# A change to a kernel

A Trainium2 kernel in raw Bass. Each change is traced through the code before it is run; then its result is given, and at the end why.

## The inputs

From the reference program:

~~~python
kernel_name = 'mk_hybrid_d2_jaxref_r8_af8f7c'
~~~

The reference program's inputs, by name, type and shape:

~~~text
L0_attn_a_x: float32 [4, 1024, 128]
L0_attn_a_W_in: float32 [512, 128]
L0_attn_a_conv_w: float32 [256, 4]
L0_attn_a_conv_b: float32 [256]
L0_attn_a_W_xproj: float32 [33, 256]
L0_attn_a_A_log: float32 [16]
L0_attn_a_D_param: float32 [256]
L0_attn_a_W_out: float32 [128, 256]
L0_attn_b_qkv_weight: float32 [384, 128]
L0_attn_b_proj_weight: float32 [128, 128]
L0_attn_b_proj_bias: float32 [128]
L0_ffn_router_W: float32 [128, 15]
L0_ffn_router_b: float32 [15]
L0_ffn_sW1: float32 [128, 128]
L0_ffn_sb1: float32 [128]
L0_ffn_sW2: float32 [128, 128]
L0_ffn_sb2: float32 [128]
L0_ffn_eW1: float32 [15, 128, 128]
L0_ffn_eb1: float32 [15, 128]
L0_ffn_eW2: float32 [15, 128, 128]
L0_ffn_eb2: float32 [15, 128]
L1_attn_a_Wq: float32 [128, 128]
L1_attn_a_Wk: float32 [128, 128]
L1_attn_a_Wv: float32 [128, 128]
L1_attn_a_Wbeta: float32 [64, 128]
L1_attn_a_bbeta: float32 [64]
L1_attn_a_Wmix: float32 [64, 128]
L1_attn_a_bmix: float32 [64]
L1_attn_a_Wout: float32 [128, 128]
L1_attn_a_bout: float32 [128]
L1_attn_a_ln_g: float32 [128]
L1_attn_a_ln_b: float32 [128]
L1_attn_b_W_qkv: float32 [384, 128]
L1_attn_b_b_qkv: float32 [384]
L1_attn_b_W_o: float32 [128, 128]
L1_attn_b_b_o: float32 [128]
L1_ffn_router_W: float32 [128, 15]
L1_ffn_router_b: float32 [15]
L1_ffn_sW1: float32 [128, 128]
L1_ffn_sb1: float32 [128]
L1_ffn_sW2: float32 [128, 128]
L1_ffn_sb2: float32 [128]
L1_ffn_eW1: float32 [15, 128, 128]
L1_ffn_eb1: float32 [15, 128]
L1_ffn_eW2: float32 [15, 128, 128]
L1_ffn_eb2: float32 [15, 128]
~~~

## The kernel

This version passes the check below. Parts that the changes do not touch are left out, as marked.

~~~python
from contextlib import ExitStack
import numpy as np
import concourse.bass as bass
from concourse import mybir
P = 128
BATCH, SEQ = 4, 1024
TILES = BATCH * SEQ // P
TPB = SEQ // P
GT = 4
BLK = GT * P
BLOCKS = TILES // GT
LN_EPS = 1e-5
F32 = mybir.dt.float32
# ... lines 14 to 18 left out
AX = mybir.AxisListType
class Chain:
    def __init__(self, eng, sem, base=0):
        self.eng, self.sem, self.base, self.n = eng, sem, base, 0
    def link(self, ins):
        self.n += 1
        ins.then_inc(self.sem, 1)
        self.eng.wait_ge(self.sem, self.base + self.n)
class Banks:
    def __init__(self, psum):
        self.psum, self.taken = psum, 0
    def take(self, *dims):
        n = int(np.prod(dims)) // BLK
        banks = self.psum[:, self.taken:self.taken + n, :].rearrange("p n k -> p (n k)")
        self.taken += n
        letters = " ".join("abcd"[:len(dims)])
        return banks.rearrange(f"p ({letters}) -> p {letters}", **dict(zip("abcd", dims)))
# ... lines 36 to 41 stand in the diff
    angle = np.arange(SEQ, dtype=np.float32)[None, :] * inv_freq[d % 2][:, None]
    later = np.triu(np.ones((P, P), np.float32), 1)
    minus = np.float32(-1e30)
    t = np.arange(P)
    chunk, middle = t // 32, t // 32 * 32 + 15
    same = chunk[:, None] == chunk[None, :]
    before_mid = (same & (t[:, None] <= middle[None, :])).astype(np.float32)
    to_target = (same & (t[:, None] <= t[None, :])).astype(np.float32)
    totals = (chunk[:, None] == np.arange(4)[None, :]).astype(np.float32)
    return {
        "const": {
            "ident": ident,
            "ones": np.ones((1, BLK), np.float32),
            "minus_half": np.full((P, 8), -0.5, np.float32),
            "head4": np.kron(np.eye(P // 4, dtype=np.float32), np.ones((4, 4), np.float32)),
            "order": np.tile(np.arange(15, 0, -1, dtype=np.float32), (P, GT, 1)),
        },
        "mamba": {
            "sum_mid": to_target - before_mid,
            "sum_rest": (same & (t[:, None] > t[None, :])).astype(np.float32),
            "sum_sel": np.concatenate([totals, totals * (t <= middle).astype(np.float32)[:, None]], axis=1),
            "chunk_mask": totals,
            "chunk_causal": to_target,
            "ones_col": np.ones((P, 1), np.float32),
        },
        "ret": {
            "head_sel": np.kron(np.eye(P // 4, dtype=np.float32), np.ones((4, 1), np.float32)),
            "half": np.full((P, 1), 0.5, np.float32),
            "cos": np.cos(angle),
            "sin": np.sin(angle) * np.where(d < 2, -1, 1).astype(np.float32)[:, None],
        },
# ... lines 73 to 79 stand in the diff
    sel = np.zeros((P, 2, 2, P), np.float32)
    for c in range(P):
        head, d = c % 32 // 8, c % 8
        for i, parts in enumerate(((0, 1, 0), (0, 0, 1))):
            for k, part in enumerate(parts):
                sel[c, i, part, 32 * head + 8 * (k + 1) + d] = 1.0
    return sel
class Prenorm:
    def __init__(self, nc, ctx, const, x, name, xt_ps, parities=2):
        self.nc, self.const, self.x = nc, const, x
        def sb(n, shape):
            return ctx.enter_context(nc.sbuf_tensor(f"{name}_{n}", shape, F32))
        def sem(n):
            return nc.alloc_semaphore(f"{name}_{n}")
# ... lines 94 to 98 left out
        self.xt = sb("xt", [P, parities, BLK])
# ... lines 100 to 134 left out
    def transpose(self, pe, q):
        pe.wait_ge(self.xn_ready, q + 1)
        pe.wait_ge(self.xt_ready, q)
        for j in range(GT):
            ins = pe.transpose(self.xt_ps[:, j, :], self.xn[:, j, :], self.const["ident"][:, :])
        ins.then_inc(self.xt_ps_ready, 1)
    def copy(self, act, q, p, xt_used=None):
# ... lines 142 to 144 left out
        self.nc.scalar.copy(self.xt[:, p, :], self.xt_ps[:, :, :]).then_inc(self.xt_ready, 1)
NS = 16
SW = 32
DI = 2 * P
HALVES = 2
# ... lines 150 to 157 left out
STEP_ROWS = 16
def mamba_stage(nc, x, const, w, loaded, name):
    with ExitStack() as ctx:
        def sb(n, shape, dt=F32):
            return ctx.enter_context(nc.sbuf_tensor(f"{name}_{n}", shape, dt))
        def sem(n):
            return nc.alloc_semaphore(f"{name}_{n}")
        y = sb("y", [P, HALVES, BATCH, SEQ])
        gate = sb("gate", [P, HALVES, BATCH, SEQ])
        xc = sb("xc", [P, HALVES, BATCH, SEQ])
        flag = sb("flag", [1, 1], I32)
        coef_dram = nc.dram_tensor(f"{name}_coef_dram", [SEQ, 3 * BATCH * NS], F32, kind="Internal").ap()
# ... lines 170 to 172 left out
def mamba_scan(nc, x, const, w, loaded, name, y, gate, xc, flag, coef_dram):
    with ExitStack() as ctx:
        def sb(n, shape, dt=F32):
            return ctx.enter_context(nc.sbuf_tensor(f"{name}_{n}", shape, dt))
        def sem(n):
            return nc.alloc_semaphore(f"{name}_{n}")
# ... lines 179 to 207 left out
        bound_a = sb("bound_a", [P, SEQ])
        bound_v = sb("bound_v", [P, SEQ])
# ... lines 210 to 214 left out
        cmax = sb("cmax", [P, TPB])
# ... lines 216 to 229 left out
        block = ctx.enter_context(nc.Block())
        RING = 6
        def tiles(eng, scan):
            with eng.Fori(0, TPB - 2) as tt:
                scan(tt, 2)
            scan(TPB - 2, 1)
            scan(TPB - 1, 0)
        @block.sync
        def _(sp):
            with sp.Fori(0, TPB) as tt:
                sp.wait_ge(out_coef_ready, tt + 1)
                sp.dma_start(coef_dram[bass.ds(tt * P, P), :], out_coef[:, :, :, :]).then_inc(coef_stored, 16)
            sp.wait_ge(coef_stored, 16 * TPB)
# ... lines 243 to 260 left out
        def _(pe):
            pe.wait_ge(*loaded)
            pe.wait_ge(init_done, 1)
            def project(a, tr_free):
                pe.wait_ge(norm.xn_ready, a + 1)
                pe.wait_ge(gt_ready, tr_free)
                for j in range(BATCH):
                    ins = pe.transpose(tr_ps[:, j, :], norm.xn[:, j, :], const["ident"][:, :])
                ins.then_inc(norm.xt_ps_ready, 1)
                pe.wait_ge(norm.xt_ready, a + 1)
                for i in range(2 * HALVES):
                    pe.wait_ge(ring_used, RING * a + max(i - 1, 0))
                    pe.matmul(ring_ps[:, i % 2, :, :], w["in"][:, i, :], norm.xt[:, 0, :], start=True, stop=True)\
# ... lines 274 to 289 left out
            def scan(tt, more):
                for i in range(HALVES):
                    pe.wait_ge(ring_used, RING * tt + 4 + i - 1)
                    for b in range(BATCH):
                        ins = pe.transpose(ring_ps[:, i, b, :], xc_now[:, i, b, :], const["ident"][:, :])
# ... lines 295 to 298 left out
                for i in range(4):
                    ins = pe.transpose(tr_ps[:, i, :], coef[:, i, :], const["ident"][:, :])
# ... lines 301 to 318 left out
                for i in range(HALVES):
                    for k in range(CHUNKS):
                        cols = slice(CHUNK * k, CHUNK * (k + 1))
# ... lines 322 to 385 left out
        def _(dve):
# ... lines 387 to 392 left out
            def tile_of(a):
                return lambda j: j * TPB + a
            def convolve(a):
                link = Chain(dve, conv_link, CONV_STEPS * a).link
                for i in range(HALVES):
                    dve.wait_ge(ring_used, RING * a + i + 1)
                    link(nc.vector.tensor_scalar(cv[:, i, :, :], xp[:, i, :, 0:P], w["conv_w"][:, i, 0:1],
                                                 w["conv_b"][:, i:i + 1], ALU.mult, ALU.add))
# ... lines 401 to 408 left out
            def gates(a):
                for i in range(HALVES):
                    dve.wait_ge(tz_done, HALVES * a + i + 1)
                    nc.vector.scalar_tensor_tensor(gate[:, i, :, bass.ds(a * P, P)], tz[:, i, :, :], 1.0,
                                                   ring_ps[:, i, :, :], ALU.add, ALU.mult).then_inc(ring_used, 1)
# ... lines 414 to 450 left out
            def scan(tt, more):
                chain = Chain(dve, link_sem, 1 + STEPS * tt)
                link = chain.link
                now = bass.ds(tt * P, P)
# ... lines 455 to 478 left out
                for b in range(BATCH):
                    rows = slice(SW * b, SW * (b + 1))
# ... lines 481 to 483 left out
                nc.vector.tensor_copy(bound_v[:, now], tr_ps[:, 3, :]).then_inc(tr_used, 1)
# ... lines 485 to 519 left out
            end = Chain(dve, link_sem, 1 + STEPS * TPB)
# ... lines 521 to 533 left out
def mamba_steps(nc, name, y, xc, flag, coef_dram):
    with ExitStack() as ctx:
        rows = ctx.enter_context(nc.sbuf_tensor(f"{name}_rows", [P, STEP_ROWS, 3, BATCH, NS], F32))
# ... lines 537 to 544 left out
        def _(sp):
            failed = sp.value_load(flag[0:1, 0:1], min_val=0, max_val=1)
            with sp.If(failed > 0):
                with sp.Fori(0, PIECES) as n:
                    sp.wait_ge(rows_used, n)
                    src = coef_dram[bass.ds(n * STEP_ROWS, STEP_ROWS), :]
                    sp.dma_start(rows[:, :, :, :, :].rearrange("p t k b s -> p t (k b s)"),
                                 src.unsqueeze(0).to_broadcast([P, STEP_ROWS, 3 * BATCH * NS])).then_inc(rows_loaded, 16)
        @block.vector
        def _(dve):
            failed = dve.value_load(flag[0:1, 0:1], min_val=0, max_val=1)
            with dve.If(failed > 0):
# ... lines 557 to 559 left out
                with dve.Fori(0, PIECES) as n:
                    dve.wait_ge(rows_loaded, 16 * (n + 1))
                    chain = Chain(dve, step_link, 1 + n * (OPS * STEP_ROWS))
                    for r in range(STEP_ROWS):
# ... lines 564 to 566 left out
                        xt = xc[:, :, :, bass.ds(t, 1)].to_broadcast([P, HALVES, BATCH, NS])
# ... lines 568 to 574 left out
                    nc.vector.tensor_copy(hx[:, 0, 0, 0:1], rows[:, 0, 0, 0, 0:1]).then_inc(rows_used, 1)
                    dve.wait_ge(rows_used, n + 1)
def mamba_output(nc, x, const, w, name, y, gate, xc):
    with ExitStack() as ctx:
# ... lines 579 to 585 left out
        def _(dve):
# ... lines 587 to 599 left out
            with dve.Fori(0, BATCH) as b:
                for p in range(2):
                    mix(2 * b + p, b, p)
                for p in range(2):
# ... lines 604 to 606 left out
                    nc.vector.tensor_tensor(xq, o_ps[:, p, :, :], xq, ALU.add).then_inc(added, 1)
# ... lines 608 to 623 left out
def ffn_stage(nc, x, const, w, loaded, name, out=None, fetch=None):
    with ExitStack() as ctx:
        def sb(n, shape, dt=F32):
            return ctx.enter_context(nc.sbuf_tensor(f"{name}_{n}", shape, dt))
        def sem(n):
            return nc.alloc_semaphore(f"{name}_{n}")
# ... lines 630 to 640 left out
        top = sb("top", [P, GT])
# ... lines 642 to 662 left out
        if out is not None:
            stored = sem("stored")
            @block.sync
            def _(sp):
                with sp.Fori(0, BLOCKS) as g:
                    sp.wait_ge(acc_done, NE * (g + 1) + Y_BANKS - 1)
                    rows = bass.ds(g * GT, GT)
                    sp.dma_start(out[:, rows, :], x[:, rows, :]).then_inc(stored, 16)
# ... lines 671 to 846 left out
BPB = BLOCKS // BATCH
def linear_attention_stage(nc, x, const, w, loaded, name):
    with ExitStack() as ctx:
        def sb(n, shape, dt=F32):
            return ctx.enter_context(nc.sbuf_tensor(f"{name}_{n}", shape, dt))
        def sem(n):
            return nc.alloc_semaphore(f"{name}_{n}")
# ... lines 854 to 887 left out
        def _(pe):
            pe.wait_ge(*loaded)
            def first(b, p):
# ... lines 891 to 894 left out
                pe.matmul(q_ps[:, :], w["q"][:, :], norm.xt[:, p, :], start=True, stop=True).then_inc(q_ready, 1)
# ... lines 896 to 908 left out
            def second(b, p):
# ... lines 910 to 953 left out
        def _(act):
            act.wait_ge(one_set, 1)
            def first(b, p, start=False):
# ... lines 957 to 982 left out
        def _(dve):
# ... lines 984 to 987 left out
            def heads(b):
# ... lines 989 to 1006 left out
            def add(b, p):
# ... lines 1008 to 1010 left out
                nc.vector.tensor_tensor(xq, y_ps[:, :, :], xq, ALU.add).then_inc(x_done, 1)
# ... lines 1012 to 1033 left out
def retention_stage(nc, x, const, w, loaded, name, fetch=None):
    with ExitStack() as ctx:
        def sb(n, shape, dt=F32):
            return ctx.enter_context(nc.sbuf_tensor(f"{name}_{n}", shape, dt))
        def sem(n):
            return nc.alloc_semaphore(f"{name}_{n}")
# ... lines 1040 to 1082 left out
        block = ctx.enter_context(nc.Block())
        def exists(q):
            return not isinstance(q, int) or 0 <= q < BLOCKS
        def run(eng, prologue, iteration, epilogue):
# ... lines 1087 to 1089 left out
            with eng.Fori(1, BATCH - 1) as b:
# ... lines 1091 to 1101 left out
        def _(pool):
            pool.wait_ge(*loaded)
            def rotate(a):
                for i in range(2):
                    pool.wait_ge(ring_used, RING * a + 2 * i + 2)
                    pool.wait_ge(phi_ready, a)
                    nc.gpsimd.tensor_tensor(rot[:, i, :], rope_a[:, i, :], rope_b[:, i, :], ALU.add)\
                        .then_inc(rot_ready, 1)
            def products(q, p, m):
                pool.wait_ge(carried, DECAYS * q + m + 1)
                for s in POOL_STATES[m]:
                    st = state[:, m, s, :]
                    ins = nc.gpsimd.tensor_tensor(st, st, phi[:, p, 0, :], ALU.mult)
# ... lines 1115 to 1119 left out
            def keep(a):
# ... lines 1121 to 1123 left out
                nc.gpsimd.tensor_tensor(res[:, tiles, :], norm.xn[:, :, :], w["out_bias"][:, :].unsqueeze(1).to_broadcast(row),
                                        ALU.add)
                nc.gpsimd.tensor_tensor(x[:, tiles, :], x[:, tiles, :], w["ln_b"][:, :].unsqueeze(1).to_broadcast(row),
                                        ALU.add).then_inc(res_ready, 1)
# ... lines 1128 to 1146 left out
        def _(pe):
            pe.wait_ge(*loaded)
            pe.wait_ge(weights_ready, 3)
            def ring(a, p, which):
                for i in which:
                    pe.wait_ge(ring_used, RING * a + max(i - 1, 0))
                    pe.matmul(ring_ps[:, i % 2, :], w["w"][:, i, :], norm.xt[:, p, :], start=True, stop=True)\
                        .then_inc(ring_ready, 1)
            def decay(a, p, i):
                pe.wait_ge(mix_tanh_done, a)
                pe.wait_ge(tanh_done, DECAYS * a + i)
                pe.matmul(beta_ps[:, :], w["w"][:, W_BETA + i, :], norm.xt[:, p, :], start=True, stop=True)\
                    .then_inc(beta_ps_ready, 1)
            def mix_logits(a, p):
                pe.wait_ge(tanh_done, DECAYS * (a + 1))
                for j in range(GT):
                    pe.matmul(mix_ps[:, j, :], norm.xt[:, p, j * P:(j + 1) * P], mix_w[:, :], start=True, stop=False)
                    ins = pe.matmul(mix_ps[:, j, :], const["ones"][0:1, 0:P], mix_b[:, :], start=False, stop=True)
                ins.then_inc(mix_ps_ready, 1)
            def sums(q, m):
# ... lines 1167 to 1169 left out
                for j in range(GT):
                    cols = slice(j * P, (j + 1) * P)
# ... lines 1172 to 1176 left out
            def transpose_y(q):
                pe.wait_ge(ytok_ready, q + 1)
                pe.wait_ge(z_ready, q)
                for j in range(GT):
                    ins = pe.transpose(y_ps[:, j, :], ytok[:, j, :], const["ident"][:, :])
# ... lines 1182 to 1222 left out
        def _(act):
# ... lines 1224 to 1230 left out
            def sigmoids(a, p, first=False):
# ... lines 1232 to 1234 left out
                if not first:
                    act.wait_ge(carried, DECAYS * (a - 1))
                nc.scalar.activation(beta[:, p, :, :], th[:, :, :], ACT.Identity, bias=w["half"][:, :], scale=0.5)\
                    .then_inc(beta_ready, 1)
                act.wait_ge(mix_tanh_done, a + 1)
                if not first:
                    act.wait_ge(ytok_ready, a - 1)
                nc.scalar.activation(mix[:, p, 0, :, :], mix_th[:, :, :], ACT.Identity, bias=w["half"][:, :], scale=0.5)
                nc.scalar.activation(mix[:, p, 1, :, :], mix_th[:, :, :], ACT.Identity, bias=w["half"][:, :], scale=-0.5)\
# ... lines 1244 to 1255 left out
            def prologue():
# ... lines 1257 to 1259 left out
                sigmoids(0, 0, first=True)
# ... lines 1261 to 1275 left out
        def _(dve):
# ... lines 1277 to 1281 left out
            def rope(a, p):
                now = slice(p * BLK, (p + 1) * BLK)
                for i in range(4):
# ... lines 1285 to 1287 left out
                    nc.vector.tensor_tensor(dst[:, i // 2, :], ring_ps[:, i % 2, :], table[:, now], ALU.mult)\
                        .then_inc(ring_used, 1)
            def features(a, p, first=False):
# ... lines 1291 to 1294 left out
                if not first:
                    dve.wait_ge(prod_pool, DECAYS * (a - 1))
                nc.vector.scalar_tensor_tensor(phi[:, p, :, :], rot[:, :, :], 0.0, ex[:, :, :], ALU.max, ALU.add)\
# ... lines 1298 to 1304 left out
            def scans(q, p, m):
# ... lines 1306 to 1310 left out
                for s in range(STATES):
                    ins = nc.vector.tensor_tensor_scan(
                        state[:, m, s, :], beta[:, p, m, :], phi[:, p, 1, :] if s == 0 else kv[:, p, s - 1, :],
                        0.0 if p == 0 else carry[:, m, s:s + 1], ALU.mult, ALU.add)
# ... lines 1315 to 1318 left out
                for s in range(STATES):
                    if s in POOL_STATES[m]:
                        continue
                    st = state[:, m, s, :]
                    ins = nc.vector.tensor_tensor(st, st, phi[:, p, 0, :], ALU.mult)
                ins.then_inc(prod_dve, 1)
            def divide(q, p):
# ... lines 1326 to 1332 left out
                for m in range(DECAYS):
                    ins = nc.vector.tensor_tensor(ym[:, m, :, :, :], num_ps[:, m, :, :, :],
                                                  rd[:, m, :, :].unsqueeze(2).to_broadcast([P, GT, HD4, RH]), ALU.mult)
# ... lines 1336 to 1338 left out
                nc.vector.tensor_tensor(ytok[:, :, :], y0, y1, ALU.add).then_inc(ytok_ready, 1)
            def add_residual(q):
                dve.wait_ge(res_ready, q + 1)
                dve.wait_ge(y_ready, q + 1)
                nc.vector.tensor_tensor(z[:, :, :], y_ps[:, :, :], res[:, bass.ds(q * GT, GT), :], ALU.add)\
# ... lines 1344 to 1355 left out
            def finish(q):
# ... lines 1357 to 1362 left out
                chain.link(nc.vector.tensor_tensor(zn[:, :, :], zn[:, :, :],
                                                   w["ln_g"][:, :].unsqueeze(1).to_broadcast([P, GT, P]), ALU.mult))
                xq = x[:, bass.ds(q * GT, GT), :]
                nc.vector.tensor_tensor(xq, xq, zn[:, :, :], ALU.add).then_inc(x_done, 1)
                dve.wait_ge(x_done, q + 1)
            def prologue():
# ... lines 1369 to 1371 left out
                features(0, 0, first=True)
# ... lines 1373 to 1396 left out
            run(dve, prologue, iteration, epilogue)
HEADS, HD = 16, 8
HT = 4
UNITS = BATCH * HT
PROBS = 6
VW = 32
KTS = ((0, 4), (1, 8))
# ... lines 1404 to 1423 stand in the diff
        at = [[] for _ in range(E_STEPS)]
        def put(*pairs):
# ... lines 1426 to 1433 stand in the diff
        put((11, ("oev", u, 0)), (12, ("otr", u, 0)))
        if u < UNITS - 1:
            put((13 if t % 2 == 0 else 14, ("sh", u + 1, 0)))
        if t == 0 and b == 0:
            put(*zip((4, 6, 8, 10), stack_events(b, 2)), *zip((15, 17, 19, 21), stack_events(b, 3)))
        if t == 0 and b > 0:
            put(*zip((5, 6, 8, 9), output_events(b - 1)), *zip((10, 15, 18, 21), stack_events(b, 3)))
        if b < BATCH - 1:
            q = BPB * (b + 1)
            if t == 1:
# ... lines 1444 to 1452 stand in the diff
def output_events(b):
    return [("ao", b, 0), ("y", b, 0), ("ao", b, 1), ("y", b, 1)]
MISC = ("xt", "qk", "v", "st", "sh", "otr", "ao", "y")
def softmax_stage(nc, x, const, w, loaded, name):
    with ExitStack() as ctx:
        def sb(n, shape, dt=F32):
            return ctx.enter_context(nc.sbuf_tensor(f"{name}_{n}", shape, dt))
        def sem(n):
            return nc.alloc_semaphore(f"{name}_{n}")
# ... lines 1462 to 1464 left out
        o_ps = banks.take(BLK)
        misc_ps = banks.take(GT, P)
        norm = Prenorm(nc, ctx, const, x, name + "_n", parities=1, xt_ps=misc_ps)
        xt = norm.xt[:, 0, :]
        sel = sb("sel", [P, 2, 2, P], F32R)
        full = sb("full", [P, BLK])
        parts = sb("parts", [P, 2, 2, SEQ], F32R)
# ... lines 1472 to 1477 stand in the diff
        o_sb = sb("o_sb", [P, BLK])
# ... lines 1479 to 1484 stand in the diff
        m_ready, m_done, neg_link, neg_ready = sem("m_ready"), sem("m_done"), sem("neg_link"), sem("neg_ready")
# ... lines 1486 to 1492 stand in the diff
        masks = [sum(d >= 0 for d in diagonal[:n + 1]) for n in range(E_STEPS)]
        MASKS = masks[-1]
        def low(n):
# ... lines 1496 to 1501 stand in the diff
            return (m_ps[:, j % 6, :], 6) if u == 0 else (m_ps[:, j % 2, :], 2)
        def run(event, step):
            for ev in START:
                event(*ev)
            for u in range(UNITS):
                for n in range(E_STEPS):
                    step(u, n)
                    for ev in UNIT_EVENTS[u][n]:
                        event(*ev)
        block = ctx.enter_context(nc.Block())
        @block.gpsimd
        def _(pool):
            nc.gpsimd.memset(v_pad[:, :, :, :, HD + 1:VW], 0.0)
# ... lines 1515 to 1520 stand in the diff
                    pool.wait_ge(norm.xn_ready, q + 1)
                    tiles = x[:, q * GT:(q + 1) * GT, :]
                    nc.gpsimd.tensor_tensor(tiles, tiles, w["o_row"][:, :].unsqueeze(1).to_broadcast([P, GT, P]),
                                            ALU.add).then_inc(bias_added, 1)
                if kind == "qk":
                    q, i = at
                    now = slice(q % BPB * BLK, (q % BPB + 1) * BLK)
                    pool.wait_ge(misc_used, place["qk", q, i] + 1)
                    nc.gpsimd.tensor_tensor(parts[:, i, 1, now], full[:, :], parts[:, i, 0, now], ALU.subtract)\
                        .then_inc(low_ready, 1)
                if kind == "sh":
                    u, qb = at
                    shifted = stack[:, 0, u % HT, qb * BLK:(qb + 1) * BLK]
                    pool.wait_ge(misc_used, place["sh", u, qb] + 1)
                    nc.gpsimd.tensor_tensor(shifted, shifted, shift[:, :], ALU.add).then_inc(shift_added, 1)
            def step(u, n):
                if diagonal[n] >= 0:
                    pool.wait_ge(exp_done, E_STEPS * u + n + 1)
                    square = prob[:, (E_STEPS * u + n) % PROBS, :, low(n):low(n) + P]
# ... lines 1540 to 1542 left out
        @block.tensor
        def _(pe):
            pe.wait_ge(*loaded)
            pe.wait_ge(sel_ready, 1)
            pe.wait_ge(ones_set, 1)
            pe.wait_ge(pads_set, 1)
            def scores(u, n):
                qb, kt, pair, _, _ = ESTEPS[n]
# ... lines 1551 to 1557 stand in the diff
                    rows = slice(32 * (2 * pair + j), 32 * (2 * pair + j) + 32)
                    ins = pe.matmul(e_ps[:, n % 2, j, low(n):BLK], stack[rows, 1, u % HT, kt * P:(kt + 1) * P],
                                    stack[rows, 0, u % HT, qb * BLK + low(n):(qb + 1) * BLK], start=True, stop=True)
                ins.then_inc(score_ready, 1)
            def values(u, t):
                n = 2 * t
                qb, kt, _, first, last = ESTEPS[n]
                pe.wait_ge(exp_done, E_STEPS * u + n + 2)
                if diagonal[n] >= 0:
                    pe.wait_ge(masked, MASKS * u + masks[n + 1])
                if first:
                    pe.wait_ge(o_copied, 2 * u + qb) if u or qb else None
                if u % HT == 0 and t in (0, 4):
                    pe.wait_ge(misc_used, place["v", BPB * (u // HT) + 1] + 1)
                for g in range(HT):
                    ins = pe.matmul(o_ps[VW * g:VW * (g + 1), low(n):BLK], v_pad[:, u // HT % 2, kt, HT * (u % HT) + g, :],
                                    prob[:, (E_STEPS * u + n + g // 2) % PROBS, g % 2, low(n):BLK],
                                    start=first, stop=last, skip_group_check=True, tile_position=(0, VW * g))
# ... lines 1576 to 1582 left out
            def event(kind, *at):
                if kind in MISC:
                    here = place[kind, *at]
                    if here:
                        pe.wait_ge(misc_used, here)
                if kind == "xt":
                    q, = at
                    pe.wait_ge(norm.xn_ready, q + 1)
                    for j in range(GT):
                        ins = pe.transpose(misc_ps[:, j, :], norm.xn[:, j, :], const["ident"][:, :])
                    ins.then_inc(misc_ready, 1)
                if kind == "qk":
                    q, i = at
                    pe.matmul(misc_ps[:, :, :], w["qk"][:, i, :], xt, start=True, stop=True).then_inc(misc_ready, 1)
                if kind == "v":
                    for j in range(GT):
                        ins = pe.matmul(misc_ps[:, j, :], xt[:, j * P:(j + 1) * P], w["v"][:, :], start=True, stop=True)
                    ins.then_inc(misc_ready, 1)
                if kind == "st":
                    b, t, i, p = at
                    rows = slice(32 * t, 32 * t + 32)
                    pe.wait_ge(low_ready, 2 * (BPB * b + p) + i + 1)
                    for part in range(2):
                        ins = pe.matmul(misc_ps[:, :, :], sel[rows, i, part, :], parts[rows, i, part, p * BLK:(p + 1) * BLK],
                                        start=(part == 0), stop=(part == 1))
# ... lines 1608 to 1624 stand in the diff
                    for j in range(GT):
                        ins = pe.transpose(misc_ps[:, j, :], neg[:, qb, j, :], const["ident"][:, :])
                    ins.then_inc(misc_ready, 1)
                if kind == "otr":
                    u, qb = at
                    pe.wait_ge(o_copied, 2 * u + qb + 1)
                    for j in range(GT):
                        ins = pe.transpose(misc_ps[:, j, :], o_sb[:, j * P:(j + 1) * P], const["ident"][:, :])
                    ins.then_inc(misc_ready, 1)
                if kind == "ao":
                    b, p = at
                    for j in range(GT):
                        ins = pe.transpose(misc_ps[:, j, :], ao[:, b % 2, GT * p + j, :, :], const["ident"][:, :])
                    ins.then_inc(misc_ready, 1)
                if kind == "y":
# ... lines 1640 to 1643 left out
            values(UNITS - 1, PV_STEPS - 2)
            values(UNITS - 1, PV_STEPS - 1)
# ... lines 1646 to 1648 left out
        def _(act):
            act.wait_ge(*loaded)
            nc.scalar.copy(sel[:, :, :, :], w["sel"][:, :, :, :]).then_inc(sel_ready, 1)
            def step(u, n):
                done = E_STEPS * u + n
                act.wait_ge(score_ready, done + 1)
                if done >= PROBS:
                    act.wait_ge(pv_done, (done - PROBS) // 2 + 1)
                nc.scalar.activation(prob[:, done % PROBS, :, low(n):BLK], e_ps[:, n % 2, :, low(n):BLK], ACT.Exp,
                                     scale=float(HD) ** -0.5).then_inc(exp_done, 1)
            def event(kind, *at):
                if kind in ("xt", "qk", "st", "sh", "ao"):
                    act.wait_ge(misc_ready, place[kind, *at] + 1)
                if kind == "xt":
                    nc.scalar.copy(xt, misc_ps[:, :, :]).then_inc(misc_used, 1)
                if kind == "qk":
                    q, i = at
# ... lines 1666 to 1668 left out
                    nc.scalar.activation(parts[:, i, 0, q % BPB * BLK:(q % BPB + 1) * BLK], misc_ps[:, :, :], ACT.Identity,
                                         bias=w["qk_b"][:, i:i + 1]).then_inc(misc_used, 1)
                if kind == "st":
                    b, t, i, p = at
                    if b > 0:
                        act.wait_ge(score_ready, E_STEPS * (HT * (b - 1) + t + 1))
                    nc.scalar.activation(stack[:, i, t, p * BLK:(p + 1) * BLK], misc_ps[:, :, :], ACT.Identity,
                                         bias=w["shift_rows"][:, i:i + 1]).then_inc(misc_used, 1)
                if kind == "sh":
                    u, qb = at
                    if 2 * u + qb:
                        act.wait_ge(shift_added, 2 * u + qb)
                    nc.scalar.copy(shift[:, :], misc_ps[:, :, :]).then_inc(misc_used, 1)
                if kind == "oev":
                    u, qb = at
                    k = 2 * u + qb
                    act.wait_ge(pv_done, PV_STEPS * u + (KTS[0][1] if qb == 0 else PV_STEPS))
                    if k:
                        act.wait_ge(misc_ready, place["otr", *divmod(k - 1, 2)] + 1)
                    nc.scalar.copy(o_sb[:, :], o_ps[:, :]).then_inc(o_copied, 1)
                if kind == "ao":
                    nc.scalar.copy(aot[:, :], misc_ps[:, :, :]).then_inc(misc_used, 1)
            run(event, step)
            for ev in END:
                event(*ev)
        @block.vector
        def _(dve):
            nc.vector.memset(neg[:, :, :, :], 0.0).then_inc(pads_set, 1)
            dve.wait_ge(*loaded)
            dve.wait_ge(pads_set, 1)
            def event(kind, *at):
                if kind == "stat":
                    q, = at
                    norm.statistics(dve, q)
                    dve.wait_ge(norm.rstd_ready, q + 1)
                    if q:
                        dve.wait_ge(misc_ready, place["xt", q - 1] + 1)
                    for j in range(GT):
                        ins = nc.vector.tensor_scalar(norm.xn[:, j, :], x[:, q * GT + j, :], norm.mv[:, j, 0:1],
                                                      norm.rstd[:, j:j + 1], ALU.subtract, ALU.mult)
                    ins.then_inc(norm.xn_ready, 1)
                if kind == "v":
                    q, = at
                    dve.wait_ge(misc_ready, place["v", q] + 1)
                    dve.wait_ge(ones_set, 1)
                    heads = [P, GT, HEADS, HD]
                    nc.vector.tensor_tensor(v_pad[:, q // BPB % 2, q % BPB * GT:(q % BPB + 1) * GT, :, 0:HD],
# ... lines 1716 to 1743 stand in the diff
                        nc.vector.scalar_tensor_tensor(neg[:, qb, :, 1:P:32], top, -1.0, high, ALU.mult, ALU.subtract)\
                            .then_inc(neg_ready, 1)
                if kind == "otr":
                    u, qb = at
                    b, t = divmod(u, HT)
                    dve.wait_ge(misc_ready, place["otr", u, qb] + 1)
                    heads = misc_ps[:, :, :].rearrange("p t (h c) -> p t h c", c=VW)
                    nc.vector.reciprocal(rsum[:, :, :], heads[:, :, :, HD]).then_inc(rsum_ready, 1)
                    dve.wait_ge(rsum_ready, 2 * u + qb + 1)
                    nc.vector.tensor_tensor(ao[:, b % 2, GT * qb:GT * (qb + 1), HT * t:HT * (t + 1), :], heads[:, :, :, 0:HD],
                                            wide(rsum[:, :, :], HD), ALU.mult).then_inc(misc_used, 1)
                if kind == "y":
                    b, p = at
                    q = BPB * b + p
                    dve.wait_ge(misc_ready, place["y", b, p] + 1)
                    dve.wait_ge(bias_added, q + 1)
                    xq = x[:, q * GT:(q + 1) * GT, :]
                    nc.vector.tensor_tensor(xq, misc_ps[:, :, :], xq, ALU.add).then_inc(misc_used, 1)
            run(event, lambda u, n: None)
            for ev in END:
# ... lines 1764 to 1770 stand in the diff
                src, key = arrays[n], n[len(prefix):]
                if key.startswith("dram_"):
                    homes[key] = src
                    continue
                shape = list(src.shape)
                if key in ROW_FOR_ALL:
                    shape[0] = P
                    src = src.to_broadcast(shape)
                homes[key] = ctx.enter_context(nc.sbuf_tensor("s_" + n, shape, src.dtype))
                index = tuple(slice(None) for _ in shape)
                copies.append((homes[key][index], src))
            return homes, copies
        x = ctx.enter_context(nc.sbuf_tensor("x", [P, TILES, P], F32))
# ... lines 1784 to 1793 stand in the diff
            @block.sync
            def _(sp):
                for dst, src in first:
                    sp.dma_start(dst, src).then_inc(load_first, 16)
                for dst, src in rest:
                    sp.dma_start(dst, src).then_inc(load_rest, 16)
        have_first, have_rest = (load_first, 16 * len(first)), (load_rest, 16 * len(rest))
        def stage(build, *args, **kwargs):
# ... lines 1802 to 1809 stand in the diff
        load_ffn1 = ctx.enter_context(nc.semaphore("load_ffn1"))
        have_ffn1 = (load_ffn1, 16 * len(ffn1_copies))
        have_layer1 = (load_layer1, 16 * len(layer1))
        stage(ffn_stage, x, const, ffn0, have_rest, "ffn0a", fetch=(layer1, load_layer1))
# ... lines 1814 to 1819 stand in the diff
ROW_FOR_ALL = ("a_log", "ln_g", "ln_b", "out_bias", "v_row", "o_row")
def host_layout(a):
    def t(m):
        return np.swapaxes(m, -1, -2)
    def ffn(p):
        w1 = np.concatenate([a[p + "eW1"], a[p + "sW1"][None]])
        w2 = np.concatenate([a[p + "eW2"], a[p + "sW2"][None]])
        return {
            "w1": w1.transpose(1, 0, 2), "w2": w2.transpose(1, 0, 2),
            "b1": t(np.concatenate([a[p + "eb1"], a[p + "sb1"][None]])),
            "b2": np.concatenate([a[p + "eb2"], a[p + "sb2"][None]]),
# ... lines 1831 to 1834 left out
    mamba = {
# ... lines 1836 to 1845 left out
    lin = {"q": t(qkv[:P]), "kv": t(qkv[P:]), "proj": t(a[m + "proj_weight"]), "proj_b": a[m + "proj_bias"][None]}
    m = "L1_attn_a_"
    c = np.arange(P)
    head, swapped = c // HD4, c // HD4 * HD4 + (c + HD4 // 2) % HD4
    rows = [a[m + "Wq"], a[m + "Wq"][swapped], a[m + "Wk"], a[m + "Wk"][swapped]]
    rows += [a[m + "Wv"][head * HD4 + i] for i in range(HD4)]
    rows += [a[m + "Wbeta"][head * DECAYS + i] for i in range(DECAYS)]
    ret = {
        "w": np.stack([t(r) for r in rows], axis=1),
# ... lines 1855 to 1862 left out
    soft = {
        "qk": np.stack([t(qkv[:P]), t(qkv[P:2 * P])], axis=1), "v": t(qkv[2 * P:]),
# ... lines 1865 to 1868 left out
    for name, group in (("mamba", mamba), ("ffn0", ffn("L0_ffn_")), ("lin", lin), ("ret", ret),
                        ("ffn1", ffn("L1_ffn_")), ("soft", soft)):
# ... lines 1871 to 1873 left out
    return {n: np.ascontiguousarray(v) for n, v in sent.items()}
def kernel(**inputs):
    import concourse.bacc as bacc
    from concourse.bass_utils import run_bass_kernel_spmd
    sent = host_layout({n: np.asarray(v) for n, v in inputs.items()})
    nc = bacc.Bacc("TRN2", target_bir_lowering=False, num_devices=1)
    arrays = {n: nc.dram_tensor("in_" + n, v.shape, mybir.dt.from_np(v.dtype), kind="ExternalInput").ap()
              for n, v in sent.items()}
    out = nc.dram_tensor("out_x", (BATCH, SEQ, P), F32, kind="ExternalOutput").ap()
# ... lines 1883 to 1885 left out
~~~

## The check

Each version is built for the chip and then run in the instruction-level simulator with its race detector on. The run must end, and the outputs must be finite and agree with the reference within bounds. A version can fail by a data race, a semaphore race, a deadlock, NaN or inf, wrong values, a read of memory that it has not written, or a refusal by the build. The simulator fills memory that was never written with NaN and refuses most reads of bytes that still belong to an earlier tile. The race detector takes semaphore waits and drains, with what follows from them, as order. Queue order serves between TensorE's matmuls and transposes, except in the row-tile case below; on another engine it does not order a compute instruction's write after an earlier compute instruction's read, whatever the distance. It also counts as data races, when nothing orders them, two engines on one PSUM bank and 32-partition quadrant, reads included; two matmuls from different row tiles of one tiling mode into one bank and quadrant; and two Pool instructions in which different Q7 cores both read or both write the same 16 partitions, the cores being counted from each operand's start partition. A wait on an engine's compute instruction covers its earlier compute instructions. Most reads of SBUF or PSUM bytes last written under another tensor's name are refused, padding included.

## Change 1, to the kernel above

~~~diff
--- before.py
+++ after.py
@@ -36,6 +36,7 @@
 def wide(col, n):
     return col.unsqueeze(len(col.shape)).to_broadcast(list(col.shape) + [n])
 def shape_constants():
+    HOST_BF16 = mybir.dt.np(BF16)
     ident = np.eye(P, dtype=np.float32)
     d = np.arange(P) % 4
     inv_freq = (np.float32(1.0) / np.float32(10000.0) ** (np.arange(2, dtype=np.float32) / np.float32(2))).astype(np.float32)
@@ -73,7 +74,9 @@
         "soft": {
             "sel": select_parts(),
             "shift_rows": np.stack([np.zeros(P), t % 32 < 2], axis=1).astype(np.float32),
-            "causal": np.concatenate([np.zeros((P, BLK - P), np.float32), later * minus], axis=1),
+            "head_rows": (t[:, None] // 32 == np.arange(4)[None, :]).astype(np.float32),
+            "ident_bf": ident.astype(HOST_BF16),
+            "causal": (later * minus).astype(HOST_BF16),
         },
     }
 def select_parts():
@@ -1404,20 +1407,27 @@
 E_STEPS = 2 * sum(n for _, n in KTS)
 PV_STEPS = E_STEPS // 2
 PV_LAG = 4
-M_STEPS = 12 * HT
-M_FIRST = GT * HT
 def exp_steps():
     return [(qb, kt, pair, kt == 0, kt == n - 1) for qb, n in KTS for kt in range(n) for pair in range(HT // 2)]
-def max_steps():
-    return [(i, half, g) for i in range(TPB) for half in range(1 + i // GT) for g in range(HT)]
+def max_jobs():
+    jobs = []
+    for i in range(TPB):
+        for half in range(1 + i // GT):
+            width = min(BLK, (i + 1) * P - half * BLK)
+            heads = BLK // width
+            jobs += [(i, half, width, range(g, g + heads)) for g in range(0, HT, heads)]
+    return jobs
+M_JOBS = len(max_jobs())
+M_FIRST = sum(i < GT for i, _, _, _ in max_jobs())
 def stack_events(b, t):
     return [("st", b, t, i, p) for p in range(2) for i in range(2)]
 def softmax_events():
-    start = [("stat", 0), ("xt", 0), ("qk", 0, 0), ("qk", 0, 1), ("st", 0, 0, 0, 0), ("st", 0, 0, 1, 0), ("v", 0), ("stat", 1)]
+    first, second = stack_events(0, 0), stack_events(0, 1)
+    start = [("stat", 0), ("xt", 0), ("qk", 0, 0), ("qk", 0, 1), first[0], first[1], ("own", 0, 0), ("v", 0), ("stat", 1)]
     start += [("m", 0, j) for j in range(M_FIRST)]
-    start += [("xt", 1), ("qk", 1, 0), ("qk", 1, 1), ("st", 0, 0, 0, 1), ("st", 0, 0, 1, 1), ("sh", 0, 0)]
-    start += [("m", 0, j) for j in range(M_FIRST, M_FIRST + 16)] + [("v", 1)] + stack_events(0, 1)[:2]
-    start += [("m", 0, j) for j in range(M_FIRST + 16, M_STEPS)] + stack_events(0, 1)[2:]
+    start += [("xt", 1), ("qk", 1, 0), ("qk", 1, 1), first[2], first[3], ("own", 0, 1), ("sh", 0, 0)]
+    start += [("m", 0, j) for j in range(M_FIRST, M_FIRST + 10)] + [("v", 1)] + second[:2] + [("own", 1, 0)]
+    start += [("m", 0, j) for j in range(M_FIRST + 10, M_JOBS)] + second[2:] + [("own", 1, 1)]
     units = []
     for u in range(UNITS):
         b, t = divmod(u, HT)
@@ -1426,8 +1436,8 @@
             for n, ev in pairs:
                 at[n].append(ev)
         if u < UNITS - 1:
-            for j in range(M_STEPS):
-                at[j * E_STEPS // M_STEPS].append(("m", u + 1, j))
+            for j in range(M_JOBS):
+                at[j * E_STEPS // M_JOBS].append(("m", u + 1, j))
         put((1, ("sh", u, 1)))
         if u > 0:
             put((3, ("oev", u - 1, 1)), (4, ("otr", u - 1, 1)))
@@ -1444,9 +1454,11 @@
                 put((2, ("stat", q)), (6, ("xt", q)), (8, ("qk", q, 0)), (10, ("qk", q, 1)), (12, ("stat", q + 1)),
                     (16, ("v", q)), (17, ("xt", q + 1)), (19, ("qk", q + 1, 0)), (21, ("qk", q + 1, 1)))
             if t == 2:
-                put((6, ("v", q + 1)), *zip((8, 10, 16, 18), stack_events(b + 1, 0)))
+                put(*zip((6, 8, 10, 15), stack_events(b + 1, 0)), (17, ("v", q + 1)))
             if t == 3:
                 put(*zip((6, 8, 10, 15), stack_events(b + 1, 1)), *zip((17, 19, 21, 22), stack_events(b + 1, 2)))
+        if u + 2 < UNITS:
+            put((9, ("own", u + 2, 0)), (16, ("own", u + 2, 1)))
         units.append(at)
     end = [("oev", UNITS - 1, 1), ("otr", UNITS - 1, 1)] + output_events(BATCH - 1)
     return start, units, end
@@ -1472,6 +1484,7 @@
         stack = sb("stack", [P, 2, HT, SEQ], F32R)
         v_pad = sb("v_pad", [P, 2, TPB, HEADS, VW])
         prob = sb("prob", [P, PROBS, 2, BLK])
+        own = sb("own", [P, 2, HT, SEQ], F32R)
         mx = sb("mx", [P, TPB, 2, HT])
         neg = sb("neg", [P, 2, GT, P])
         shift = sb("shift", [P, BLK])
@@ -1479,6 +1492,7 @@
         rsum = sb("rsum", [P, GT, HT])
         ao = sb("ao", [P, 2, TPB, HEADS, HD])
         aot = sb("aot", [P, BLK])
+        own_first, own_ready, top_ready = sem("own_first"), sem("own_ready"), sem("top_ready")
         sel_ready, pads_set, ones_set = sem("sel_ready"), sem("pads_set"), sem("ones_set")
         misc_ready, misc_used, low_ready, bias_added = (
             sem("misc_ready"), sem("misc_used"), sem("low_ready"), sem("bias_added"))
@@ -1486,7 +1500,7 @@
         score_ready, exp_done, masked, pv_done = sem("score_ready"), sem("exp_done"), sem("masked"), sem("pv_done")
         o_copied, rsum_ready, shift_added = sem("o_copied"), sem("rsum_ready"), sem("shift_added")
         START, UNIT_EVENTS, END = softmax_events()
-        ESTEPS, MSTEPS = exp_steps(), max_steps()
+        ESTEPS, MJOBS = exp_steps(), max_jobs()
         everything = START + [ev for at in UNIT_EVENTS for step in at for ev in step] + END
         place = {ev: n for n, ev in enumerate(ev for ev in everything if ev[0] in MISC)}
         diagonal = [kt - GT * qb for qb, kt, _, _, _ in ESTEPS]
@@ -1496,6 +1510,11 @@
             return P * max(diagonal[n], 0)
         def stacked(u, p):
             return max(place["st", *divmod(u, HT), i, p] for i in range(2)) + 1
+        def own_rows(eng, u, p, done):
+            now = slice(p * BLK, (p + 1) * BLK)
+            four = [P, HT, BLK]
+            eng.tensor_tensor(own[:, u % 2, :, now], stack[:, 0, u % HT, now].unsqueeze(1).to_broadcast(four),
+                              w["head_rows"][:, :].unsqueeze(2).to_broadcast(four), ALU.mult).then_inc(done, 1)
         def m_bank(u, j):
             if u == 0 and j % 6 >= 2:
                 return e_ps[:, (j % 6 - 2) // 2, j % 2, :], 6
@@ -1515,6 +1534,12 @@
             nc.gpsimd.memset(v_pad[:, :, :, :, HD:HD + 1], 1.0).then_inc(ones_set, 1)
             pool.wait_ge(*loaded)
             def event(kind, *at):
+                if kind == "own":
+                    u, p = at
+                    if u > 0:
+                        pool.wait_ge(misc_used, place["st", *divmod(u, HT), 0, p] + 1)
+                        pool.wait_ge(m_ready, M_JOBS * (u - 1))
+                        own_rows(nc.gpsimd, u, p, own_ready)
                 if kind == "stat":
                     q, = at
                     norm.invert(pool, q)
@@ -1551,7 +1576,7 @@
                 if n == 0 or (n % E_STEPS and ESTEPS[n - 1][0] != qb):
                     pe.wait_ge(shift_added, 2 * u + qb + 1)
                 if u == 0 and n == 0:
-                    pe.wait_ge(m_done, M_STEPS)
+                    pe.wait_ge(m_done, M_JOBS)
                 if E_STEPS * u + n >= 2:
                     pe.wait_ge(exp_done, E_STEPS * u + n - 1)
                 for j in range(2):
@@ -1608,17 +1633,22 @@
                     ins.then_inc(misc_ready, 1)
                 if kind == "m":
                     u, j = at
-                    i, half, g = MSTEPS[j]
+                    i, half, width, heads = MJOBS[j]
                     bank, back = m_bank(u, j)
-                    width = min(BLK, (i + 1) * P - half * BLK)
-                    rows = slice(32 * g, 32 * g + 32)
                     if j in (0, M_FIRST):
-                        pe.wait_ge(misc_used, stacked(u, int(j > 0)))
-                    if M_STEPS * u + j >= back:
-                        pe.wait_ge(m_done, M_STEPS * u + j + 1 - back)
-                    pe.matmul(bank[:, 0:width], stack[rows, 0, u % HT, i * P:(i + 1) * P],
-                              stack[rows, 1, u % HT, half * BLK:half * BLK + width], start=True, stop=True)\
-                        .then_inc(m_ready, 1)
+                        p = int(j > 0)
+                        pe.wait_ge(misc_used, stacked(u, p))
+                        pe.wait_ge(*((own_first, p + 1) if u == 0 else (own_ready, 2 * (u - 1) + p + 1)))
+                    if M_JOBS * u + j >= back:
+                        pe.wait_ge(m_done, M_JOBS * u + j + 1 - back)
+                    for n, g in enumerate(heads):
+                        here = bank[:, n * width:(n + 1) * width]
+                        ins = pe.matmul(here, own[:, u % 2, g, i * P:(i + 1) * P],
+                                        stack[:, 1, u % HT, half * BLK:half * BLK + width], start=True, stop=half != i // GT)
+                        if half == i // GT:
+                            ins = pe.matmul(here[:, width - P:width], w["ident_bf"][:, :], w["causal"][:, :],
+                                            start=False, stop=True)
+                    ins.then_inc(m_ready, 1)
                 if kind == "sh":
                     u, qb = at
                     pe.wait_ge(neg_ready, 2 * u + qb + 1)
@@ -1716,28 +1746,28 @@
                                             misc_ps[:, :, :].rearrange("p t (h d) -> p t h d", d=HD),
                                             w["v_row"][:, :].rearrange("p (h d) -> p h d", d=HD).unsqueeze(1)
                                             .to_broadcast(heads), ALU.add).then_inc(misc_used, 1)
+                if kind == "own" and at[0] == 0:
+                    u, p = at
+                    dve.wait_ge(misc_used, place["st", 0, 0, 0, p] + 1)
+                    own_rows(nc.vector, u, p, own_first)
                 if kind == "m":
                     u, j = at
-                    i, half, g = MSTEPS[j]
+                    i, half, width, heads = MJOBS[j]
                     bank, _ = m_bank(u, j)
-                    width = min(BLK, (i + 1) * P - half * BLK)
-                    done = M_STEPS * u + j
+                    done = M_JOBS * u + j
                     dve.wait_ge(m_ready, done + 1)
-                    if half == i // GT:
-                        if half == 1:
-                            dve.wait_ge(m_done, done + 1 - HT)
-                        so_far = -3.0e38 if half == 0 else mx[:, i, 0, g:g + 1]
-                        nc.vector.tensor_tensor_reduce(bank[:, 0:width], bank[:, 0:width], w["causal"][:, BLK - width:BLK],
-                                                       1.0, so_far, ALU.add, ALU.max, mx[:, i, half, g:g + 1])\
-                            .then_inc(m_done, 1)
-                    else:
-                        nc.vector.tensor_reduce(mx[:, i, half, g:g + 1], bank[:, 0:width], AX.X, ALU.max).then_inc(m_done, 1)
-                    if j in (M_FIRST - 1, M_STEPS - 1):
+                    nc.vector.tensor_reduce(mx[:, i, half, heads.start:heads.stop],
+                                            bank[:, 0:width * len(heads)].rearrange("p (g k) -> p g k", k=width),
+                                            AX.X, ALU.max).then_inc(m_done, 1)
+                    if j in (M_FIRST - 1, M_JOBS - 1):
                         qb = int(j > M_FIRST)
-                        top = mx[:, GT * qb:GT * (qb + 1), qb, :]
+                        top = mx[:, GT * qb:GT * (qb + 1), 0, :]
                         dve.wait_ge(m_done, done + 1)
                         if u:
                             dve.wait_ge(misc_ready, place["sh", u - 1, qb] + 1)
+                        if qb == 1:
+                            nc.vector.tensor_tensor(top, top, mx[:, GT:TPB, 1, :], ALU.max).then_inc(top_ready, 1)
+                            dve.wait_ge(top_ready, u + 1)
                         high = neg[:, qb, :, 0:P:32]
                         nc.vector.tensor_scalar(high.bitcast(F32R), top, -1.0, None, ALU.mult).then_inc(neg_link, 1)
                         dve.wait_ge(neg_link, 2 * u + qb + 1)
@@ -1764,7 +1794,8 @@
                 event(*ev)
 def hybrid_kernel(nc, arrays, out):
     with ExitStack() as ctx:
-        def resident(prefix):
+        early = ctx.enter_context(ExitStack())
+        def resident(prefix, ctx=ctx):
             names = [n for n in arrays if n.startswith(prefix)]
             homes, copies = {}, []
             for n in names:
@@ -1784,10 +1815,11 @@
         load_first = ctx.enter_context(nc.semaphore("load_first"))
         load_rest = ctx.enter_context(nc.semaphore("load_rest"))
         const, const_copies = resident("const_")
-        mamba, mamba_copies = resident("mamba_")
         const["psum"] = ctx.enter_context(nc.psum_tensor("psum", [P, 8, BLK], F32))
         ffn0, ffn0_copies = resident("ffn0_")
-        lin, lin_copies = resident("lin_")
+        soft, soft_copies = resident("soft_")
+        mamba, mamba_copies = resident("mamba_", early)
+        lin, lin_copies = resident("lin_", early)
         first = [(x[:, :, :], arrays["x"].rearrange("b (t p) c -> p (b t) c", p=P))] + const_copies + mamba_copies
         rest = ffn0_copies + lin_copies
         with nc.Block() as block:
@@ -1802,8 +1834,7 @@
             with nc.cleanup_on_exit():
                 build(nc, *args, **kwargs)
         stage(mamba_stage, x, const, mamba, have_first, "mamba")
-        ret, ret_copies = resident("ret_")
-        soft, soft_copies = resident("soft_")
+        ret, ret_copies = resident("ret_", early)
         layer1 = ret_copies + soft_copies
         ffn1_copies = [(dst, arrays["ffn1_" + n]) for n, (dst, _) in zip(ffn0, ffn0_copies)]
         load_layer1 = ctx.enter_context(nc.semaphore("load_layer1"))
@@ -1814,6 +1845,7 @@
         stage(linear_attention_stage, x, const, lin, have_rest, "lin")
         stage(ffn_stage, x, const, ffn0, have_rest, "ffn0b")
         stage(retention_stage, x, const, ret, have_layer1, "ret", fetch=(ffn1_copies, load_ffn1))
+        early.close()
         stage(ffn_stage, x, const, ffn0, have_ffn1, "ffn1a")
         stage(softmax_stage, x, const, soft, have_layer1, "soft")
         stage(ffn_stage, x, const, ffn0, have_ffn1, "ffn1b", out=out.rearrange("b (t p) c -> p (b t) c", p=P))
~~~

### Trace

1. The hunks in order.
- Constants: `head_rows` [128, 4] fp32; `ident_bf` and `causal`, bf16 [128, 128].
- `max_jobs` replaces `max_steps`; `M_JOBS`, `M_FIRST`.
- Event lists gain `("own", u, p)`; at t == 2 the stack events move earlier and `v` moves to step 17.
- New buffer `own` [P, 2, HT, SEQ] F32R; semaphores `own_first`, `own_ready`, `top_ready`; helper `own_rows`.
- Pool runs `own` for u > 0, VectorE for u = 0.
- TensorE `m`: full-height score matmuls plus a bf16 mask matmul, packed per bank.
- VectorE `m`: one `tensor_reduce` per job, then a max over halves.
- SBUF: `mamba`, `lin`, `ret` weights go on `early`, closed after retention.

2. Counts. Tile i = 0 has width 128, heads 4, one job. Tile 1 has width 256, two jobs. Tile 2 has width 384, heads 512 // 384 = 1, four jobs. Tile 3 has four jobs. So M_FIRST = 11. Tiles 4 to 7: half 0 gives 4 jobs each; half 1 gives 1, 2, 4, 4. That is 27, so M_JOBS = 38. E_STEPS = 2·(4+8) = 24. Job j sits at step j·24 // 38: j = 10 at step 6, j = 11 at step 6, j = 37 at step 23. `sh(u+1, 0)` at step 13 or 14 needs `neg_ready` from job 10, which comes earlier. `sh(u, 1)` at step 1 needs job 37 of the previous unit's list. Both are met in list order.

3. Is `own` produced before TensorE waits for it? `own(u+2, p)` is put in unit u at steps 9 and 16, and its readers `m(u+2)` run in unit u+1. Pool increments `own_ready` in the order own(1,0), own(1,1), own(2,0), so the value after own(u, p) is 2(u−1)+p+1, which is the TensorE wait. For u = 1 these are 1 and 2; for u = 15 they are 29 and 30, from unit 13. VectorE gives `own_first` 1 and 2, each listed before jobs 0 and 11 in `start`. The counts match.

4. Do the stack events precede their `own`? Unit 0: own(2,0) at step 9 waits for st(0,2,0,0) at step 4; own(2,1) at 16 waits for st(0,2,0,1) at step 8. Unit 1: own(3) uses stacks from unit 0. Unit 2: own(4) uses st(1,0,0,0) at 6 and st(1,0,0,1) at 10. Unit 3: own(5) uses steps 6 and 10. Unit 4: own(6) uses unit 3, steps 17 and 21. Unit 5: own(7) uses unit 4, steps 10 and 18. Every producer is earlier in the list, so no cycle forms.

5. Reuse of slot `u % 2`. Pool writes `own[:, u % 2]`, last read by `m(u−2)`. The wait `pool.wait_ge(m_ready, M_JOBS * (u - 1))` counts all jobs of units 0 to u−2: 38 for u = 2, 532 for u = 15. `m_ready` hangs on the last matmul of each job, which closes this read-before-write. For u = 1 the wait is 0 on a fresh slot.

6. `own_rows` reads `stack[:, 0, t]`, which Pool's `sh` later rewrites in place. For u = 0 VectorE reads. The chain own_first → m → m_ready → reduce → `neg_ready` → TensorE `sh` → ScalarE copy → `misc_used` → Pool `sh` orders it. For p = 1, `own(0,1)` reads columns 512 to 1023 while `sh(0,0)` writes 0 to 511, disjoint. For u > 0 the same chain starts from `own_ready`: `sh(u, qb)` waits `misc_used` at its place, which follows `neg_ready` 2u+qb+1 and the job that waited for own(u, qb). The next ScalarE `st` onto the same t waits `score_ready` of the earlier unit, which follows `shift_added`. All 128 rows of `stack` are written by `st`. Ordered.

7. Pool neighbours. The check flags two unordered Pool instructions in which different cores both read or both write the same 16 partitions. `own`, `stack` and `head_rows` all start at partition 0, so each core keeps its 16 partitions. Successive `own_rows` write disjoint columns or slots. Pool touches no PSUM here.

8. PSUM bits in a packed bank. For job 0 the order is score g0 (start), mask g0, score g1 (start), mask g1, and so on to g3. The Trainium skill, PSUM — Partial Sum Buffer, states that a first matmul clears bits, not data, over the bank, then sets them where it writes. Each mask matmul directly follows its own score matmul, so it accumulates, and finished groups keep their data. No two groups are open together. Multi-head jobs are always diagonal: off-diagonal jobs have width 512. All matmuls use 128 rows, so the row-tile conflict does not arise inside `m`. `ident.T @ causal` adds −1e30 where key > query, finite in bf16.

9. Score values. `own[:, g]` is q with rows outside 32g..32g+31 multiplied by zero, so contraction over 128 rows equals the old 32-row contraction, given finite `stack`. The copy is taken before the shift, as the old read was. Rounding an already F32R value again changes nothing visible in the printed lines.

10. Bank reuse. `back` is 6 for unit 0 and 2 after. Job (1,0) has global index 38, bank 0, and waits `m_done` ≥ 37. Unit 0 last used `m_ps` bank 0 at j = 36, count 37. Job (1,1) waits 38 for j = 37 in bank 1. As 38 is even, parity continues in later units. `e_ps` handover waits `m_done` ≥ M_JOBS. Closed.

11. `mx` on VectorE. For qb = 1, `top` reads half 0 and half 1 of tiles 4 to 7, all written, after `m_done` ≥ done+1; `top_ready` reaches u+1 once per unit. The next unit's reduces overwrite `mx` after reads by the `neg` instructions. The last read increments `neg_ready`, which VectorE does not wait on in the printed lines. For tiles 4 to 7: job 11 of unit u+1 follows the `neg` wait `misc_ready` at sh(u, 0) only, and VectorE `otr` waits on `misc_ready` places. In unit u, `otr(u−1,1)` at step 4 follows `sh(u,1)` at step 1, whose TensorE side waited `neg_ready` 2u+2; job 11 comes at step 6, so it is covered. In unit 0 there is no such `otr`, so job (1,11) needs another path: TensorE passed `sh(0,1)` at step 1 before issuing it, and VectorE waits `m_ready`. That path holds in every unit. For tiles 0 to 3, TensorE passed `sh(u,0)` before job (u+1, 0), including `sh(0,0)` in `start`. Closed.

12. Moved `v(q+1)` at unit t = 2, step 17. It reads `xt`, unchanged until the next batch's `xt` events. It writes the `v_pad` slot of the other parity, first read in unit t = 0 behind the `misc_used` wait on `place["v", ...]`. Later than before, still in time.

13. Space. Softmax buffers per partition: `x` 16, `own` 32, `stack` 32, `v_pad` 32, `prob` 24, `parts` 16, `ao` 8, `neg` 4, `sel`, `full`, `shift`, `o_sb`, `aot`, `xt`, `xn` 2 each: about 178 KiB before weights. The Trainium skill, SBUF — State Buffer, gives about 208 KiB usable. The ffn weight total is not formed here. `soft` now also lives during mamba, about 5 KiB more; that total cannot be formed. `early` holds the last allocations and the semaphores entered on `ctx` take no SBUF. The definitions of `BF16` and `F32R` are in left-out lines 14 to 18.

14. Legality. A Pool `tensor_tensor` writing F32R already exists for `parts` and `stack`. The other points are an F32R stationary over 128 rows, a bf16 matmul accumulating onto an F32R group, and zero-step middle and inner broadcasts. The Trainium skill does not say that any is refused.

15. Weighing. No deadlock, race or value error follows from the printed lines. The open risks are SBUF space and builder checks, both possible, neither shown. The riskiest new access is Pool's overwrite of `own[:, u % 2]`, closed by `pool.wait_ge(m_ready, M_JOBS * (u - 1))`. The forecast is a pass.

Verdict before the run: it passes the check (chance of passing: 66 in 100).

### Result

The version passed the check. It also gave the right result on a Trainium2 chip.

## Why change 1 passed

A near version failed with a data race:

~~~text
RaceCondition: Serialization hazard (Pool instruction with Q7 core 2 reading SBUF partitions 32-47 then Pool instruction with Q7 core 0 reading SBUF partitions 32-47): the earlier instruction is Pool instruction #170 and engine Pool is only synchronized with Pool instructions through #169 when the current instruction issues; two Q7 cores both reading, or both writing, the same 16 SBUF partitions at the same time can corrupt data and hang the Pool engine (seen on trn2 hardware). Make the Pool engine wait for the earlier instruction's completion before it issues the current one.
Earlier instruction:
[cut]
~~~

From that version to this one (the hunks that bear on the fault; 4 others are left out):

~~~diff
--- before.py
+++ after.py
@@ -75,4 +75,5 @@
             "sel": select_parts(),
             "shift_rows": np.stack([np.zeros(P), t % 32 < 2], axis=1).astype(np.float32),
+            "head_rows": (t[:, None] // 32 == np.arange(4)[None, :]).astype(np.float32),
             "ident_bf": ident.astype(HOST_BF16),
             "causal": (later * minus).astype(HOST_BF16),
@@ -1510,10 +1511,9 @@
         def stacked(u, p):
             return max(place["st", *divmod(u, HT), i, p] for i in range(2)) + 1
-        def own_copies(eng, u, p, done):
+        def own_rows(eng, u, p, done):
             now = slice(p * BLK, (p + 1) * BLK)
-            for g in range(HT):
-                rows = slice(32 * g, 32 * g + 32)
-                ins = eng.tensor_copy(own[rows, u % 2, g, now], stack[rows, 0, u % HT, now])
-            ins.then_inc(done, 1)
+            four = [P, HT, BLK]
+            eng.tensor_tensor(own[:, u % 2, :, now], stack[:, 0, u % HT, now].unsqueeze(1).to_broadcast(four),
+                              w["head_rows"][:, :].unsqueeze(2).to_broadcast(four), ALU.mult).then_inc(done, 1)
         def m_bank(u, j):
             if u == 0 and j % 6 >= 2:
@@ -1542,5 +1540,5 @@
                         pool.wait_ge(misc_used, place["st", *divmod(u, HT), 0, p] + 1)
                         pool.wait_ge(m_ready, M_JOBS * (u - 1))
-                        own_copies(nc.gpsimd, u, p, own_ready)
+                        own_rows(nc.gpsimd, u, p, own_ready)
                 if kind == "stat":
                     q, = at
~~~

The most fragile place was the new Pool work that fills `own`. The near version's `own_copies` looped over `rows = slice(32 * g, 32 * g + 32)` and issued `eng.tensor_copy(own[rows, u % 2, g, now], stack[rows, 0, u % HT, now])` with no wait between the copies; the printed waits ahead of the call are on `misc_used` and `m_ready`, not on the Pool instruction just before. The check counts Q7 cores from each operand's start partition, so for g = 1 core 0 reads partitions 32-47, while a full-height Pool instruction gives them to core 2. That is the message: core 2, then core 0, "reading SBUF partitions 32-47", with the earlier instruction #170 not waited for. The later one is likely the g = 1 copy, the earlier likely a 128-partition Pool instruction ahead of it; the message is cut. On trn2 this has been seen to corrupt data and hang the engine, as the message says; the near version was not run on a chip.

The rule comes from the check and the message. The Trainium skill, GPSIMD Engine Reference, says consecutive Pool instructions are no barrier between cores.

In `own_rows`, `own[:, u % 2, :, now]`, `stack[:, 0, u % HT, now]` and `w["head_rows"][:, :]` all start at partition 0, like the other printed Pool operands, so core and partitions always match. The mask product also writes the zero rows, so no memset of `own` is needed. The chip result was right.

The trace in hindsight. Step 7 decided it: all operands of `own_rows` start at partition 0, the hazard the near version hit. Step 5 closed the slot reuse with `M_JOBS * (u - 1)`.

Step 13 rested on left-out lines: the total during mamba, the "about 5 KiB" for `soft`, and `BF16`. Step 14 left builder legality open and leaned on existing F32R Pool writes; step 9 guessed at F32R rounding. The pass and the chip result settle space, legality of the bf16 mask matmul and broadcasts, and accuracy on these inputs.

To carry over. When a change adds Pool instructions, check each operand's start partition: a slice starting at partition 32 next to a full-height Pool instruction can put different Q7 cores on the same 16 partitions at once unless a wait for the earlier instruction's completion or an explicit drain lies between them.
